# Prepare phase rescheduled: fewer modulation-row pieces, two operand splits moved to GpSimd, PE warm-up matmuls, one stack load deferred to attention

A Trainium2 kernel in raw Bass, reviewed for correctness before it was run.

## The reference

~~~python
import numpy as np
import jax
import jax.numpy as jnp
def _softmax(x, axis=-1):
    return jax.nn.softmax(x, axis=axis)
def _gelu(x):
    return jax.nn.gelu(x, approximate=True)
def _silu(x):
    return jax.nn.silu(x)
def _sigmoid(x):
    return jax.nn.sigmoid(x)
def _layernorm(x, axis=-1, eps=1e-05):
    m = jnp.mean(x, axis=axis, keepdims=True)
    v = jnp.var(x, axis=axis, keepdims=True)
    return (x - m) / jnp.sqrt(v + eps)
def _scatter_add(tgt, idx, src, axis=0):
    return tgt.at[idx].add(src)
def _segment_sum(src, seg, n):
    return jax.ops.segment_sum(src, seg, n)
kernel_name = 'mk_adaln_d1_jaxref_r4_3fd88b'
def setup_inputs(seed: int=0):
    np.random.seed(seed)
    _w = jnp.asarray
    def _L0_attn_setup():
        import jax, jax.numpy as jnp
        import numpy as np
        D_MODEL = 256
        NHEAD = 16
        D_K = D_MODEL // NHEAD
        MAX_REL = 256
        key = jax.random.key(seed)
        ks = jax.random.split(key, 6)
        B, S = (4, 512)
        s = 1.0 / np.sqrt(D_MODEL)
        x = jax.random.normal(ks[0], (B, S, D_MODEL), dtype=jnp.float32)
        W_qkv = jax.random.normal(ks[1], (D_MODEL, 3 * D_MODEL), dtype=jnp.float32) * s
        b_qkv = jnp.zeros((3 * D_MODEL,), dtype=jnp.float32)
        W_out = jax.random.normal(ks[2], (D_MODEL, D_MODEL), dtype=jnp.float32) * s
        b_out = jnp.zeros((D_MODEL,), dtype=jnp.float32)
        rel_bias = jax.random.normal(ks[3], (2 * MAX_REL + 1, NHEAD), dtype=jnp.float32) * 0.02
        return {'x': x, 'W_qkv': W_qkv, 'b_qkv': b_qkv, 'W_out': W_out, 'b_out': b_out, 'rel_bias': rel_bias}
    _L0_attn_in = _L0_attn_setup()
    def _L0_ffn_setup():
        import jax, jax.numpy as jnp
        import numpy as np
        B, S, H, E, K, I = (4, 512, 256, 8, 2, 1024)
        GATE_EPS = 1e-06
        LN_EPS = 1e-05
        key = jax.random.key(seed)
        k0, k1, k2, k3 = jax.random.split(key, 4)
        x = jax.random.normal(k0, (B, S, H), jnp.float32)
        gate_w = jax.random.normal(k1, (E, H), jnp.float32) * np.float32(np.sqrt(2.0 / (H + E)))
        expert_bias = jnp.zeros((E,), jnp.float32)
        w_up = jax.random.normal(k2, (E, I, H), jnp.float32) * np.float32(np.sqrt(2.0 / (H + I)))
        w_down = jax.random.normal(k3, (E, H, I), jnp.float32) * np.float32(np.sqrt(2.0 / (H + I)))
        return {'x': x, 'gate_w': gate_w, 'expert_bias': expert_bias, 'w_up': w_up, 'w_down': w_down}
    _L0_ffn_in = _L0_ffn_setup()
    _L0_c = _w((lambda *s: np.random.randn(*s).astype(np.float32) * 0.05)(8, 256))
    _L0_wmod = _w((lambda *s: np.random.randn(*s).astype(np.float32) * 0.05)(256, 6 * 256) * 256 ** (-0.5))
    _d = {'L0_attn_x': _L0_attn_in['x'], 'L0_attn_W_qkv': _L0_attn_in['W_qkv'], 'L0_attn_b_qkv': _L0_attn_in['b_qkv'], 'L0_attn_W_out': _L0_attn_in['W_out'], 'L0_attn_b_out': _L0_attn_in['b_out'], 'L0_attn_rel_bias': _L0_attn_in['rel_bias'], 'L0_ffn_gate_w': _L0_ffn_in['gate_w'], 'L0_ffn_expert_bias': _L0_ffn_in['expert_bias'], 'L0_ffn_w_up': _L0_ffn_in['w_up'], 'L0_ffn_w_down': _L0_ffn_in['w_down'], 'L0_c': _L0_c, 'L0_wmod': _L0_wmod}
    _x0 = _d['L0_attn_x']
    _d['L0_attn_x'] = jax.random.normal(jax.random.fold_in(jax.random.key(seed), 1), (8, 512, 256), dtype=_x0.dtype)
    del _x0
    return _d
def reference(L0_attn_x, L0_attn_W_qkv, L0_attn_b_qkv, L0_attn_W_out, L0_attn_b_out, L0_attn_rel_bias, L0_ffn_gate_w, L0_ffn_expert_bias, L0_ffn_w_up, L0_ffn_w_down, L0_c, L0_wmod):
    def _L0_attn_ref(x, W_qkv, b_qkv, W_out, b_out, rel_bias):
        import jax, jax.numpy as jnp
        import numpy as np
        D_MODEL = 256
        NHEAD = 16
        D_K = D_MODEL // NHEAD
        MAX_REL = 256
        B, S, D = x.shape
        qkv = x @ W_qkv + b_qkv
        qkv = qkv.reshape(B, S, 3, NHEAD, D_K)
        q, k, v = (qkv[:, :, 0], qkv[:, :, 1], qkv[:, :, 2])
        scores = jnp.einsum('bihd,bjhd->bhij', q, k) / jnp.sqrt(jnp.float32(D_K))
        idxs = jnp.arange(S)
        rel = jnp.clip(idxs[:, None] - idxs[None, :] + MAX_REL, 0, 2 * MAX_REL)
        bias = rel_bias[rel]
        scores = scores + jnp.transpose(bias, (2, 0, 1))[None]
        attn = jax.nn.softmax(scores, axis=-1)
        out = jnp.einsum('bhij,bjhd->bihd', attn, v).reshape(B, S, D)
        return out @ W_out + b_out
    def _L0_ffn_ref(x, gate_w, expert_bias, w_up, w_down):
        import jax, jax.numpy as jnp
        import numpy as np
        B, S, H, E, K, I = (4, 512, 256, 8, 2, 1024)
        GATE_EPS = 1e-06
        LN_EPS = 1e-05
        logits = jnp.einsum('bsh,eh->bse', x, gate_w) + expert_bias
        weights = jax.nn.softmax(logits, axis=-1)
        top_w, top_i = jax.lax.top_k(weights, K)
        top_w = top_w / (jnp.sum(top_w, axis=-1, keepdims=True) + GATE_EPS)
        sparse_w = jnp.sum(jax.nn.one_hot(top_i, E, dtype=weights.dtype) * top_w[..., None], axis=-2)
        out = jnp.zeros_like(x)
        for e in range(E):
            h = jax.nn.gelu(jnp.einsum('bsh,ih->bsi', x, w_up[e]), approximate=False)
            y = jnp.einsum('bsi,hi->bsh', h, w_down[e])
            out = out + sparse_w[..., e:e + 1] * y
        mu = jnp.mean(out, axis=-1, keepdims=True)
        var = jnp.mean(jnp.square(out - mu), axis=-1, keepdims=True)
        out = (out - mu) * jax.lax.rsqrt(var + LN_EPS)
        return out + x
    x = L0_attn_x
    mod = (_silu(L0_c) @ L0_wmod).reshape(L0_c.shape[0], 6, 1, -1)
    sa, ca, ga, sb, cb, gb = (mod[:, 0], mod[:, 1], mod[:, 2], mod[:, 3], mod[:, 4], mod[:, 5])
    ga = (2 * (ga >= 0) - 1) * jnp.maximum(jnp.abs(ga), 0.25)
    gb = (2 * (gb >= 0) - 1) * jnp.maximum(jnp.abs(gb), 0.25)
    h = _layernorm(x, axis=-1) * (1 + ca) + sa
    x = x + ga * _L0_attn_ref(h, L0_attn_W_qkv, L0_attn_b_qkv, L0_attn_W_out, L0_attn_b_out, L0_attn_rel_bias)
    h = _layernorm(x, axis=-1) * (1 + cb) + sb
    x = x + gb * _L0_ffn_ref(h, L0_ffn_gate_w, L0_ffn_expert_bias, L0_ffn_w_up, L0_ffn_w_down)
    return x
_drawn_inputs = setup_inputs
def setup_inputs(seed=0):
    import zlib
    import numpy as np
    out = dict(_drawn_inputs(seed))
    spreads = {'L0_attn_b_qkv': (0.0, 0.1), 'L0_attn_b_out': (0.0, 0.1), 'L0_ffn_expert_bias': (0.0, 0.1)}
    factors = {'L0_attn_rel_bias': 62.397}
    for name, (base, spread) in spreads.items():
        noise = np.random.default_rng([zlib.crc32(name.encode()), seed]).standard_normal(out[name].shape)
        drawn = base * np.exp(spread * noise) if base else spread * noise
        out[name] = jnp.asarray(drawn.astype(out[name].dtype))
    for name, factor in factors.items():
        out[name] = (out[name] * factor).astype(out[name].dtype)
    return out
~~~

## The kernel before

This version passed the check below.

Parts that the change does not touch are left out, as marked.

~~~python
from contextlib import ExitStack
import numpy as np
import concourse.bass as bass
from concourse import mybir
F32 = mybir.dt.float32
BF16 = mybir.dt.bfloat16
I32 = mybir.dt.int32
U32 = mybir.dt.uint32
ALU = mybir.AluOpType
ACT = mybir.ActivationFunctionType
AX = mybir.AxisListType
P = 128
B, S, D = 8, 512, 256
NH, DK = 16, 16
MAXREL = 256
NE, NI = 8, 1024
LN_EPS = 1e-5
GATE_EPS = 1e-6
TB = S // P
DC = D // P
NT = B * TB
ZW = S + (TB - 1) * P
EXT = ZW + P - 1
HALF = NH // 2
NIC = NI // P
PIECES = 2
WN = DC * NI
WC = WN // 2
PARTS = 3
Q_PART = (0, 0, 1, 1, 0, 2)
K_PART = (0, 1, 0, 1, 2, 0)
KS = len(Q_PART) * DK
BIG = 3.0e38
# ... lines 34 to 43 left out
class Choice:
    def __init__(self, nc, ctx):
        def sb(name, shape, dt=F32):
            return ctx.enter_context(nc.sbuf_tensor("h_" + name, shape, dt))
# ... lines 48 to 52 left out
        self.rows_out, self.rest_out = (ctx.enter_context(nc.semaphore("h_rows_out")),
                                        ctx.enter_context(nc.semaphore("h_rest_out")))
class Ahead:
    def __init__(self, nc, ctx, ident, e_bias, h1_in):
        self.ident, self.e_bias = ident, e_bias
        self.tile = ctx.enter_context(nc.sbuf_tensor("s_tile", [P, NH, ZW], F32))
        self.loaded = [ctx.enter_context(nc.semaphore(f"s_loaded{g}")) for g in range(NH // TB)]
        def sb(name, shape, dt=F32):
            return ctx.enter_context(nc.sbuf_tensor("s_" + name, shape, dt))
        def sem(name):
            return ctx.enter_context(nc.semaphore("s_" + name))
# ... lines 64 to 83 left out
    def load_projections(self, engine, w_qkv, b_qkv):
        engine.dma_start(self.wqkv[:, :, :], w_qkv.rearrange("(c p) n -> p c n", p=P)).then_inc(self.w_in, 16)
        engine.dma_start(self.b_col[:, :], b_qkv[0:2 * D].rearrange("(c p) -> p c", p=P),
                         allow_slow_non_contiguous=True).then_inc(self.bq_in, 16)
    def store_parts(self, engine, splits, b, k, k_done):
        of, half = (0 if FOR_NEXT[k][0] == "q" else 1), int(FOR_NEXT[k][1])
        engine.wait_ge(self.split_done, k_done)
        engine.dma_start(splits[bass.ds(b, 1), of, half, :, :, :].rearrange("b s p t -> p (b s) t"),
                         self.parts[:, k % 2, :, :]).then_inc(self.parts_out[k % 2], 16)
    def load_stack(self, engine, splits, b, half):
        for k in range(2):
            engine.wait_ge(self.parts_out[k], b * 32 + half * 16 + 16)
        for stack, of, which in ((self.qs, 0, Q_PART), (self.ks, 1, K_PART)):
            for g, part in enumerate(which):
# ... lines 98 to 115 left out
FOR_NEXT = ("q0", "k0", "q1", "k1", "v0", "v1")
def prepare(nc, ahead, x, c_t, wmod, rel_rev, w_qkv, b_qkv, w_out, b_out, gate_t, expert_bias, mod_rows, ext_rows, splits, h1t):
    with ExitStack() as ctx:
        def sb(name, shape, dt=F32):
            return ctx.enter_context(nc.sbuf_tensor("a_" + name, shape, dt))
        def sem(name):
            return ctx.enter_context(nc.semaphore("a_" + name))
# ... lines 123 to 139 left out
        ps_mod = ctx.enter_context(nc.psum_tensor("a_ps_mod", [P, 512], F32))
        ps_col = ctx.enter_context(nc.psum_tensor("a_ps_col", [P, 512], F32))
        ps_t = ctx.enter_context(nc.psum_tensor("a_ps_t", [P, 2, DC, S], F32))
        ps_q = ctx.enter_context(nc.psum_tensor("a_ps_q", [P, 2, S], F32))
# ... lines 144 to 146 left out
        exp_done, one_done, rec_done, silu_done = sem("exp_done"), sem("one_done"), sem("rec_done"), sem("silu_done")
        cols_done, mod_ready, rows_copied, rows_step, rows_done = (
            sem("cols_done"), sem("mod_ready"), sem("rows_copied"), sem("rows_step"), sem("rows_done"))
        cols_ready, ext_done, ext_stored, rows_stored = sem("cols_ready"), sem("ext_done"), sem("ext_stored"), sem("rows_stored")
        stats_done, mv_done, rstd_done, less_done, xh_done = (
            sem("stats_done"), sem("mv_done"), sem("rstd_done"), sem("less_done"), sem("xh_done"))
        t_done, h_dve, h_act = sem("t_done"), sem("h_dve"), sem("h_act")
        bq_scaled, projected, qk_out, v_out = sem("bq_scaled"), sem("projected"), sem("qk_out"), sem("v_out")
        h_out = [sem("h_out0"), sem("h_out1")]
        MOD_AFTER = (3, 4, 5)
        block = ctx.enter_context(nc.Block())
        def h1_of(b):
            return ahead.h1 if b == 0 else ht[:, b % 2, :, :]
        def stores_of_slot(b):
            return (b - 1) // 2 * 16 if b > 0 else 0
        @block.sync
        def _(sp):
            def load_x(b):
                sp.dma_start(xt[:, b * TB:(b + 1) * TB, :], x[b, :, :].rearrange("(t p) d -> p t d", p=P)).then_inc(x_in[b], 16)
            sp.dma_start(ct[:, :, :], c_t.rearrange("(c p) b -> p c b", p=P)).then_inc(c_in, 16)
            load_x(0)
            sp.dma_start(wm[:, :, :], wmod.rearrange("(c p) n -> p c n", p=P)).then_inc(wm_in, 16)
            sp.dma_start(ext[:, MAXREL - 1:3 * MAXREL], rel_rev).then_inc(rel_in, 16)
            ahead.load_projections(sp, w_qkv, b_qkv)
# ... lines 171 to 174 left out
            sp.wait_ge(ext_stored, 16)
            ahead.load(sp, ext_rows, 0)
            ahead.load_weights(sp, w_qkv, b_qkv, w_out, b_out, gate_t, expert_bias)
            for k in range(2):
                ahead.store_parts(sp, splits, 0, k, k + 1)
            ahead.load_stack(sp, splits, 0, 0)
            ahead.load(sp, ext_rows, 1)
            for k in range(2, 4):
                ahead.store_parts(sp, splits, 0, k, k + 1)
            ahead.load_stack(sp, splits, 0, 1)
            sp.wait_ge(rows_done, 1)
            sp.dma_start(mod_rows, rows[:, :]).then_inc(rows_stored, 16)
            sp.wait_ge(rows_stored, 16)
        @block.gpsimd
        def _(pool):
            make_identity(pool, ident, zeroed, ident_ready)
            pool.memset(power[:, :], -0.5).then_inc(power_set, 1)
            pool.memset(flip[:, :], 0.0).then_inc(flip_zeroed, 1)
            pool.wait_ge(flip_zeroed, 1)
# ... lines 194 to 199 left out
            def deviations(b):
                at = slice(b * TB, (b + 1) * TB)
                pool.wait_ge(mv_done, (b + 1) * TB)
                pool.tensor_scalar(rstd[:, at], mv[:, at, 1], LN_EPS, None, ALU.add).then_inc(eps_added, 1)
                pool.wait_ge(eps_added, b + 1)
                pool.tensor_tensor(rstd[:, at], rstd[:, at], power[:, :], ALU.pow).then_inc(rstd_done, 1)
            def store_h(b):
                pool.wait_ge(h_dve, b + 1)
                pool.wait_ge(h_act, b + 1)
                pool.dma_start(h1t[b, :, :, :], ht[:, b % 2, :, :]).then_inc(h_out[b % 2], 16)
            def move_v(half):
                pool.tensor_copy(v[:, :, half * HALF:(half + 1) * HALF, 0:DK],
                                 ahead.v_next[:, :, half * P:(half + 1) * P].rearrange("p t (h d) -> p t h d", d=DK)).then_inc(ahead.v_moved, 1)
            for b in range(4):
                deviations(b)
            for b in range(1, B):
                store_h(b)
                if b + 3 < B:
                    deviations(b + 3)
                if b == 3:
                    pool.wait_ge(ones_set, 1)
                    pool.wait_ge(v_out, 2)
                    for half in range(2):
                        move_v(half)
                    pool.wait_ge(h_out[1], 16)
                    pool.dma_start(ahead.h1[:, :, :], h1t[1, :, :, :]).then_inc(ahead.h1_in, 16)
            pool.wait_ge(h_out[0], 16 * (B // 2 - 1))
            pool.wait_ge(h_out[1], 16 * (B // 2))
        @block.scalar
        def _(act):
            def normal(b):
                act.wait_ge(less_done, b + 1)
                for t in range(b * TB, (b + 1) * TB):
                    act.activation(xt[:, t, :], xt[:, t, :], ACT.Identity, bias=less[:, t:t + 1], scale=rstd[:, t:t + 1]
                                   ).then_inc(xh_done, 1)
            def modulate(b):
                act.wait_ge(t_done, b + 1)
                act.wait_ge(cols_ready, 2)
                at_least(act, h_out[b % 2], stores_of_slot(b))
                act.activation(h1_of(b)[:, 1, :], ps_t[:, b % 2, 1, :], ACT.Identity, bias=shift[:, 1, b:b + 1],
                               scale=scale[:, 1, b:b + 1]).then_inc(h_act, 1)
            def project_out(k):
                act.wait_ge(projected, k + 1)
                at_least(act, ahead.split_done, k - 1)
                ahead.project_out(act, FOR_NEXT[k], ps_q[:, k % 2, :]).then_inc(qk_out, 1)
            def copy_rows(j):
                act.wait_ge(mod_ready, j + 1)
                act.activation(rows[:, j * 512:(j + 1) * 512], ps_mod[0:B, :], ACT.Copy).then_inc(rows_copied, 1)
            act.wait_ge(c_in, 16)
            act.activation(ct_e[:, :, :], ct[:, :, :], ACT.Exp, scale=-1.0).then_inc(exp_done, 1)
            normal(0)
            normal(1)
            modulate(0)
            act.wait_ge(bq_scaled, 1)
            for k in range(2):
                project_out(k)
            normal(2)
            modulate(1)
            for k in range(2, 4):
                project_out(k)
            for b in range(3, B):
                normal(b)
                modulate(b - 1)
                if b in MOD_AFTER:
                    copy_rows(MOD_AFTER.index(b))
            modulate(B - 1)
        @block.vector
        def _(dve):
            def moments(b):
                tiles = range(b * TB, (b + 1) * TB)
                dve.wait_ge(x_in[b], 16)
                for t in tiles:
                    dve.bn_stats(stats[:, t, :], xt[:, t, :]).then_inc(stats_done, 1)
                for t in tiles:
                    dve.wait_ge(stats_done, t + 1)
                    dve.bn_aggr(mv[:, t, :], stats[:, t, :]).then_inc(mv_done, 1)
            def offsets(b):
                at = slice(b * TB, (b + 1) * TB)
                dve.wait_ge(rstd_done, b + 1)
                dve.scalar_tensor_tensor(out=less[:, at], in0=mv[:, at, 0], scalar=-1.0, in1=rstd[:, at],
                                         op0=ALU.mult, op1=ALU.mult).then_inc(less_done, 1)
            def modulate(b):
                dve.wait_ge(t_done, b + 1)
                at_least(dve, h_out[b % 2], stores_of_slot(b))
                dve.tensor_scalar(h1_of(b)[:, 0, :], ps_t[:, b % 2, 0, :], scale[:, 0, b:b + 1], shift[:, 0, b:b + 1],
                                  ALU.mult, ALU.add).then_inc(h_dve, 1)
            def split(k):
                out, rest = ahead.parts[:, k % 2, :, :], ahead.rest
                dve.wait_ge(qk_out, k + 1)
                if k > 1:
                    dve.wait_ge(ahead.parts_out[k % 2], 16)
                dve.tensor_copy(out[:, 0, :], ahead.qf[:, k % 2, :]).then_inc(ahead.split_step, 1)
                dve.wait_ge(ahead.split_step, k * 3 + 1)
                dve.tensor_tensor(rest[:, :], ahead.qf[:, k % 2, :], out[:, 0, :], ALU.subtract).then_inc(ahead.split_step, 1)
                dve.wait_ge(ahead.split_step, k * 3 + 2)
                dve.tensor_copy(out[:, 1, :], rest[:, :]).then_inc(ahead.split_step, 1)
                dve.wait_ge(ahead.split_step, k * 3 + 3)
                dve.tensor_tensor(out[:, 2, :], rest[:, :], out[:, 1, :], ALU.subtract).then_inc(ahead.split_done, 1)
                dve.wait_ge(ahead.split_done, k + 1)
            def values(j):
                dve.wait_ge(projected, 4 + j + 1)
                dve.wait_ge(ahead.const_in, 48)
                dve.tensor_tensor(ahead.v_next[:, 2 * j:2 * j + 2, :], ps_q[:, j, :].rearrange("p (t n) -> p t n", n=D),
                                  ahead.b_v[:, :].unsqueeze(1).to_broadcast([P, 2, D]), ALU.add).then_inc(v_out, 1)
            dve.wait_ge(exp_done, 1)
            dve.tensor_scalar(ct_e[:, :, :], ct_e[:, :, :], 1.0, None, ALU.add).then_inc(one_done, 1)
            dve.wait_ge(one_done, 1)
            dve.reciprocal(ct_e[:, :, :], ct_e[:, :, :]).then_inc(rec_done, 1)
            dve.wait_ge(rec_done, 1)
            dve.tensor_tensor(silu[:, :, :], ct[:, :, :], ct_e[:, :, :], ALU.mult).then_inc(silu_done, 1)
            moments(0)
            dve.wait_ge(rel_in, 16)
            dve.tensor_copy(ext[:, 0:MAXREL - 1], ext[:, MAXREL - 1:MAXREL].to_broadcast([NH, MAXREL - 1])).then_inc(ext_done, 1)
            dve.tensor_copy(ext[:, 3 * MAXREL:EXT], ext[:, 3 * MAXREL - 1:3 * MAXREL].to_broadcast([NH, EXT - 3 * MAXREL])).then_inc(ext_done, 1)
            offsets(0)
            dve.wait_ge(cols_done, 1)
            dve.tensor_copy(shift[:, :, :], ps_col[:, 0:DC * B]).then_inc(cols_ready, 1)
            dve.tensor_scalar(scale[:, :, :], ps_col[:, DC * B:2 * DC * B], 1.0, None, ALU.add).then_inc(cols_ready, 1)
            dve.wait_ge(ahead.bq_in, 16)
            dve.tensor_scalar(ahead.b_col[:, 0:2], ahead.b_col[:, 0:2], DK ** -0.5, None, ALU.mult).then_inc(bq_scaled, 1)
            moments(1)
            offsets(1)
            dve.wait_ge(cols_ready, 2)
            modulate(0)
            moments(2)
            split(0)
            offsets(2)
            moments(3)
            split(1)
            modulate(1)
            offsets(3)
            moments(4)
            for j in range(2):
                values(j)
            modulate(2)
            offsets(4)
            moments(5)
            modulate(3)
            offsets(5)
            moments(6)
            split(2)
            modulate(4)
            offsets(6)
            moments(7)
            split(3)
            modulate(5)
            offsets(7)
            modulate(6)
            modulate(7)
            dve.wait_ge(rows_copied, 3)
            for k, g in enumerate((2, 5)):
                dve.tensor_scalar(sgn[:, k, :], rows[:, g * D:(g + 1) * D], 0.0, 2.0, ALU.is_ge, ALU.mult).then_inc(rows_step, 1)
            for k, g in enumerate((1, 4)):
                dve.tensor_scalar(rows[:, g * D:(g + 1) * D], rows[:, g * D:(g + 1) * D], 1.0, None, ALU.add).then_inc(rows_step, 1)
            dve.wait_ge(rows_step, 4)
            dve.tensor_scalar(sgn[:, :, :], sgn[:, :, :], -1.0, None, ALU.add).then_inc(rows_step, 1)
            dve.wait_ge(rows_step, 5)
            for k, g in enumerate((2, 5)):
                dve.tensor_tensor(rows[:, g * D:(g + 1) * D], rows[:, g * D:(g + 1) * D], sgn[:, k, :], ALU.mult).then_inc(rows_step, 1)
            dve.wait_ge(rows_step, 7)
            for k, g in enumerate((2, 5)):
                last = dve.scalar_tensor_tensor(out=rows[:, g * D:(g + 1) * D], in0=rows[:, g * D:(g + 1) * D], scalar=0.25,
                                                in1=sgn[:, k, :], op0=ALU.max, op1=ALU.mult)
            last.then_inc(rows_done, 1)
        @block.tensor
        def _(pe):
            def turn(b):
                pe.wait_ge(xh_done, (b + 1) * TB)
                at_least(pe, h_dve, b - 1)
                at_least(pe, h_act, b - 1)
                for c in range(DC):
                    for t in range(TB):
                        mm = pe.transpose(ps_t[:, b % 2, c, t * P:(t + 1) * P], xt[:, b * TB + t, c * P:(c + 1) * P], ident[:, :])
                mm.then_inc(t_done, 1)
            def project(k):
                name = FOR_NEXT[k]
                if name[0] == "v":
                    pe.wait_ge(qk_out, k - 1)
                    for t in range(2):
                        for c in range(DC):
# ... lines 380 to 383 left out
                    at_least(pe, qk_out, k - 1)
                    col = ("q0", "q1", "k0", "k1").index(name) * P
                    for c in range(DC):
                        mm = pe.matmul(ps_q[:, k % 2, :], ahead.wqkv[:, c, col:col + P], ahead.h1[:, c, :],
                                       start=(c == 0), stop=(c == DC - 1))
                mm.then_inc(projected, 1)
            def mod(j):
                at_least(pe, rows_copied, j)
                for c in range(DC):
                    mm = pe.matmul(ps_mod[0:B, :], silu[:, c, :], wm[:, c, j * 512:(j + 1) * 512],
                                   start=(c == 0), stop=(c == DC - 1))
                mm.then_inc(mod_ready, 1)
            pe.wait_ge(silu_done, 1)
            pe.wait_ge(wm_in, 16)
            for j in range(2 * DC):
                for c in range(DC):
                    mm = pe.matmul(ps_col[:, j * B:(j + 1) * B], wm[:, c, j * P:(j + 1) * P], silu[:, c, :],
                                   start=(c == 0), stop=(c == DC - 1))
            mm.then_inc(cols_done, 1)
            pe.wait_ge(ident_ready, 1)
            turn(0)
            pe.wait_ge(ahead.w_in, 16)
            pe.wait_ge(h_dve, 1)
            pe.wait_ge(h_act, 1)
            for k in range(2):
                project(k)
            turn(1)
            for k in range(2, 4):
                project(k)
            turn(2)
            for k in range(4, 6):
# ... lines 415 to 419 left out
USES = ((1, "q0"), (2, "k0"), (3, "back3"), (4, "turn0"), (5, "turn1"), (6, "out0"), (7, "back0"), (8, "out1"),
        (9, "q1"), (10, "k1"), (11, "back1"), (12, "v0"), (13, "v1"), (14, "rows0"), (14.5, "rows1"), (15, "back2"),
        (15.5, "logits"))
FROM_BEFORE = ("back3", "turn0", "turn1", "out0", "out1", "rows0", "rows1", "logits")
def attention(nc, ahead, choice, x, h1t, mod_rows, ext_rows, splits, w_up_t, w_down_t, w_parts, rest_rows, h2_rows, sums):
    GROUPS = NH // TB
    BY_POOL = TB // 2
    with ExitStack() as ctx:
        def sb(name, shape, dt=F32):
            return ctx.enter_context(nc.sbuf_tensor("b_" + name, shape, dt))
        def sem(name):
            return ctx.enter_context(nc.semaphore("b_" + name))
# ... lines 432 to 450 left out
        ps_s = ctx.enter_context(nc.psum_tensor("b_ps_s", [P, 2, S], F32))
        ps_t = ctx.enter_context(nc.psum_tensor("b_ps_t", [P, TB, S], F32))
        ps_o = ctx.enter_context(nc.psum_tensor("b_ps_o", [P, S], F32))
        ps_m = ctx.enter_context(nc.psum_tensor("b_ps_m", [P, S], F32))
# ... lines 455 to 479 left out
        ALL_USES = uses_before(B - 1, "last") + len(uses_of("last"))
# ... lines 481 to 483 left out
        PE_ENDS = ("turn0", "back", "turn1a", "turn1b", "out0", "out1", "out2", "out3",
                   "rows00", "rows01", "rows10", "rows11", "logits")
        DVE_ENDS = ("ont0", "on", "ont1b", "rows0", "rows1", "scaled", "rest", "logits")
# ... lines 487 to 497 left out
        def _(sp):
# ... lines 499 to 537 left out
            def load_last():
                sp.wait_ge(v_moved, B * 2)
                sp.wait_ge(used, uses_before(B - 1, "last"))
                sp.dma_start(x_last[:, :, :], x[B - 1, :, :].rearrange("(t p) d -> p t d", p=P)).then_inc(last_in, 16)
                sp.dma_start(mod_last, mod_rows[B - 1:B, 3 * D:6 * D].to_broadcast([P, 3 * D])).then_inc(last_in, 16)
                sp.wait_ge(freed, use(B - 1, "last", "out1") + 1)
                sp.wait_ge(gab_done, B - 1)
                sp.dma_start(ga[:, :], mod_rows[B - 1:B, 2 * D:3 * D].to_broadcast([P, D])).then_inc(last_in, 16)
            def batch(b, kind):
                if kind != "first":
                    load_x(b - 1, uses_before(b, kind) - 1)
                if kind == "first":
                    sp.wait_ge(h1_in, 16)
                    for group in range(2, GROUPS):
                        ahead.load(sp, ext_rows, group)
                load_pieces(b, 0)
                if kind != "last":
                    for k in range(2):
                        ahead.store_parts(sp, splits, b + 1, k, (b + 1) * 4 + k + 1)
                store_pieces(b, 0)
                load_pieces(b, 1)
                if kind == "last":
# ... lines 560 to 579 left out
            store_h2(B - 1)
            sp.wait_ge(dve_end, by_dve("rest"))
            sp.wait_ge(rest_done, B * 2 - 1)
            sp.dma_start(rest_rows[B - 1, :, :].rearrange("(t p) d -> p t d", p=P), gated[:, :, :]).then_inc(rest_out, 16)
# ... lines 584 to 586 left out
        def _(pool):
# ... lines 588 to 596 left out
            def split_high(k, done, reads):
                at_least(pool, freed, reads)
                at_least(pool, parts_out[k % 2], (done - k % 2) * 8)
                apart(pool, pool_passed)
                pool.tensor_copy(parts[:, k % 2, 0, :], qf[:, k % 2, :]).then_inc(split_step, 1)
                pool.wait_ge(split_step, done * 3 + 1)
                pool.tensor_tensor(rest[:, :], qf[:, k % 2, :], parts[:, k % 2, 0, :], ALU.subtract).then_inc(split_step, 1)
            def split_low(k, done):
                pool.wait_ge(split_step, done * 3 + 2)
                apart(pool, pool_passed)
                pool.tensor_copy(parts[:, k % 2, 1, :], rest[:, :]).then_inc(split_step, 1)
                pool.wait_ge(split_step, done * 3 + 3)
                pool.tensor_tensor(parts[:, k % 2, 2, :], rest[:, :], parts[:, k % 2, 1, :], ALU.subtract).then_inc(split_done, 1)
            def piece_high(b, n):
                i = n % 2
# ... lines 612 to 615 left out
            def piece_low(b, n):
                i = n % 2
                pool.wait_ge(w_high, b * 4 + n + 1)
                pool.tensor_tensor(w_split[:, i, 1, :], w_raw[:, i, :], w_split[:, i, 0, :], ALU.subtract).then_inc(w_low, 1)
            def residual(b, j):
                if j == 0:
# ... lines 622 to 654 left out
            def deviation(b):
                pool.wait_ge(mv_done, (b + 1) * TB)
                at_least(pool, h2_done, b * TB)
                apart(pool, pool_passed)
                pool.tensor_scalar(rstd[:, :], mv[:, :, 1], LN_EPS, None, ALU.add).then_inc(eps_added, 1)
                pool.wait_ge(eps_added, b + 1)
                pool.tensor_tensor(rstd[:, :], rstd[:, :], power[:, :], ALU.pow).then_inc(rstd_done, 1)
# ... lines 662 to 739 left out
        def _(act):
# ... lines 741 to 752 left out
            def turn_out(c, at):
                act.wait_ge(used, at + 1)
                act.activation(ont[:, c, :], ps_m[:, :], ACT.Copy).then_inc(freed, 1)
            def outputs(g, at):
                act.wait_ge(weighed, g * TB + TB)
                at_least(act, used, at)
                act.activation(ot[:, :], ps_o[:, :], ACT.Copy).then_inc(ot_out, 1)
            def read_shared(b, n, kind):
                for m, u in uses_of(kind):
# ... lines 762 to 787 left out
            act.wait_ge(used, ALL_USES)
            act.activation(ot[:, :], ps_o[:, :], ACT.Copy).then_inc(ot_out, 1)
            act.wait_ge(pe_end, by_pe("turn1a"))
            act.activation(ont[:, 1, 0:S // 2], ps_s[:, 1, 0:S // 2], ACT.Copy).then_inc(act_end, 1)
            for j in range(2):
                at = slice(j * S // 2, (j + 1) * S // 2)
                act.wait_ge(pe_end, by_pe(f"rows{j}0"))
                act.activation(ont[:, 0, at], row_bank(j, 0), ACT.Copy).then_inc(act_end, 1)
        @block.vector
        def _(dve):
# ... lines 798 to 837 left out
            def centre(b, ts):
# ... lines 839 to 841 left out
                for t in ts:
                    dve.scalar_tensor_tensor(out=xb[:, t, :], in0=gated[:, t, :], scalar=mv[:, t, 0:1], in1=mod[:, D:2 * D],
                                             op0=ALU.subtract, op1=ALU.mult).then_inc(centred, 1)
            def normal(b, ts):
                dve.wait_ge(rstd_done, b + 1)
# ... lines 847 to 856 left out
            def largest(b):
                for t in range(b * TB, (b + 1) * TB):
                    dve.max(top[:, t, :], logits[:, t, :]).then_inc(topped, 1)
            def largest_at(b, ts):
                dve.wait_ge(topped, (b + 1) * TB)
# ... lines 862 to 939 left out
            for j in range(2):
                at = slice(j * S // 2, (j + 1) * S // 2)
                dve.wait_ge(pe_end, by_pe(f"rows{j}1"))
                dve.tensor_copy(ont[:, 1, at], row_bank(j, 1)).then_inc(dve_end, 1)
            mod = mod_last[:, 2 * D:3 * D].unsqueeze(1).to_broadcast([P, 2, D])
# ... lines 945 to 955 left out
        def _(pe):
            def score(b, n, t):
# ... lines 958 to 960 left out
                pe.matmul(ps_s[:, t % 2, :], qs[:, half, m, t * P:(t + 1) * P], ks[:, half, m, :],
                          start=True, stop=True).then_inc(scored, 1)
            def turn_scores(h, m, pair):
                at_least(pe, exped, (h - 1) * 2 + pair + 1)
# ... lines 965 to 1096 left out
            for t in range(TB):
                pe.matmul(ps_t[:, t, 0:D], ont[:, 1, t * P:(t + 1) * P], wo[:, 1, :], start=False, stop=True).then_inc(pe_end, 1)
            for j in range(2):
                pe.wait_ge(h2_done, (B - 1) * TB + 2 * j + 2)
# ... lines 1101 to 1104 left out
            for j in range(2):
                pe.wait_ge(act_end, j + 2)
                pe.wait_ge(dve_end, by_dve(f"rows{j}"))
                for t in (2 * j, 2 * j + 1):
                    for c in range(DC):
# ... lines 1110 to 1112 left out
TT = 2
ROWS = TT * P
MAX_TILES = 2 * B * S // ROWS + NE - 1
STEPS = B * S // ROWS
RUN_TILES = MAX_TILES
LAST = RUN_TILES - 1
assert RUN_TILES % 2 == 1
TABLE = RUN_TILES + 2
SPARE = 2
SLOT, LOADED = range(2)
# ... lines 1123 to 1126 left out
class Kept:
    def __init__(self, nc, ctx):
        def sb(name, shape, dt=F32):
            return ctx.enter_context(nc.sbuf_tensor("k_" + name, shape, dt))
        self.rest = sb("rest", [P, NT, D])
        self.gb = sb("gb", [P, B, D])
        self.w_ready = [ctx.enter_context(nc.semaphore(f"k_w_ready{slot}")) for slot in range(2)]
# ... lines 1134 to 1141 left out
        self.x_in = [ctx.enter_context(nc.semaphore(f"k_x_in{slot}")) for slot in range(2)]
        self.wu = sb("wu", [P, 2, PIECES, DC, NI], BF16)
        self.wd = sb("wd", [P, 2, PIECES, NIC, D], BF16)
def route(nc, kept, choice, rest_rows, mod_rows, w_parts, gate_rows, h2_rows):
    FILLS = TABLE * TT
    AT_ONCE = 8
    with ExitStack() as ctx:
        def sb(name, shape, dt=F32):
            return ctx.enter_context(nc.sbuf_tensor("c_" + name, shape, dt))
        def sem(name):
            return ctx.enter_context(nc.semaphore("c_" + name))
# ... lines 1153 to 1183 left out
        GROUPS = 2 * NT // AT_ONCE
# ... lines 1185 to 1192 left out
        ps_f = ctx.enter_context(nc.psum_tensor("c_ps_f", [P, 512], F32))
        ps_r = ctx.enter_context(nc.psum_tensor("c_ps_r", [P, 2, NT, 2 * NE], F32))
# ... lines 1195 to 1204 left out
        def _(sp):
# ... lines 1206 to 1209 left out
            sp.wait_ge(choice.rest_out, 16 * B)
            sp.dma_start(kept.rest[:, :, :], rest_rows.rearrange("b (t p) d -> p (b t) d", p=P)).then_inc(kept_in, 16)
            sp.dma_start(kept.gb[:, :, :], mod_rows[:, 5 * D:6 * D].unsqueeze(0).to_broadcast([P, B, D])).then_inc(kept_in, 16)
            sp.wait_ge(gates_out, 16)
            sp.wait_ge(kept_in, 32)
        @block.gpsimd
        def _(pool):
# ... lines 1217 to 1224 left out
            for i in range(TT):
                pool.tensor_scalar(junk[:, i:i + 1], place_in[:, :], float(B * S + i * P), None, ALU.add).then_inc(consts_ready, 1)
            pool.tensor_copy(place[:, :], place_in[:, :]).then_inc(consts_ready, 1)
            pool.tensor_copy(nums[:, :], ints[:, :]).then_inc(consts_ready, 1)
# ... lines 1229 to 1247 left out
        def _(dve):
# ... lines 1249 to 1261 left out
            dve.tensor_tensor(both[:, :, :], hot[:, 0, :, :], hot[:, 1, :, :], ALU.add).then_inc(hot_done, 1)
            dve.tensor_tensor(weights[:, :, :], logits[:, :, :], top[:, :, 0:1].to_broadcast([P, NT, NE]), ALU.subtract).then_inc(shifted, 1)
            dve.tensor_tensor(per_tok[:, 0, :], top[:, :, 1], top[:, :, 0], ALU.subtract).then_inc(shifted, 1)
            dve.wait_ge(ranked, 1)
            link(dve.tensor_copy(run[:, 0, :, :], ps_r[:, 1, :, 0:NE]))
# ... lines 1267 to 1299 left out
            for g in range(GROUPS):
# ... lines 1301 to 1306 left out
                dve.tensor_tensor(fill_by[:, g, 0, :, :], hot_fill[:, g, :, :],
                                  codes[:, at].unsqueeze(1).to_broadcast([P, FILLS, AT_ONCE]), ALU.mult).then_inc(hot_rows, 1)
                dve.tensor_scalar(fill_by[:, g, 1, :, :], hot_fill[:, g, :, :], place[:, :], None, ALU.mult).then_inc(hot_rows, 1)
            dve.wait_ge(tokens_found, 1)
            link(dve.tensor_copy(found[:, :, :], ps_f[:, 0:2 * FILLS]))
# ... lines 1312 to 1314 left out
            link(dve.tensor_tensor(source[:, 1, :], source[:, 1, :], source[:, 0, :], ALU.add))
            dve.tensor_scalar(kept.tokens[:, :], source[:, 1, :], -1.0, 0.0, ALU.add, ALU.max).then_inc(tokens_set, 1)
            dve.tensor_scalar(kept.scattered[:, :], filled[:, NE - 1:NE], 16.0 * TT, None, ALU.mult)
            link(dve.tensor_scalar(kept.filled[:, :], filled[:, :], 1.0, None, ALU.add))
# ... lines 1319 to 1352 left out
def experts(nc, kept, ident, w_parts, h2_rows, gate_rows, sums, out):
    BANKS = 4
    with ExitStack() as ctx:
        def sb(name, shape, dt=F32):
            return ctx.enter_context(nc.sbuf_tensor("d_" + name, shape, dt))
        def sem(name):
            return ctx.enter_context(nc.semaphore("d_" + name))
# ... lines 1360 to 1367 left out
        ps_x = ctx.enter_context(nc.psum_tensor("d_ps_x", [P, 2, DC * ROWS], F32))
        ps_u = ctx.enter_context(nc.psum_tensor("d_ps_u", [P, BANKS, 512], F32))
        ps_y = ctx.enter_context(nc.psum_tensor("d_ps_y", [P, TT, 512], F32))
# ... lines 1371 to 1386 left out
        BY_DVE = TB // 2
# ... lines 1388 to 1415 left out
        def _(pool):
# ... lines 1417 to 1434 left out
            def scatter(t, u):
# ... lines 1436 to 1439 left out
                for i in range(TT):
                    pool.indirect_dma_start(sums, bass.IndirectOffsetOnAxis(ap=places[:, u, 0, i:i + 1], axis=0),
                                            yo[:, u, i, :], None, compute_op=ALU.add).then_inc(y_out, 16)
            def step(t, u):
                if not is_last(t):
# ... lines 1445 to 1454 left out
            def deviations(b):
                at = slice(b * TB, (b + 2) * TB)
                pool.wait_ge(mv_done, (b + 2) * TB)
                pool.tensor_scalar(rstd[:, at], mv[:, at, 1], LN_EPS, None, ALU.add).then_inc(eps_added, 1)
                pool.wait_ge(eps_added, b // 2 + 1)
                pool.tensor_tensor(rstd[:, at], rstd[:, at], power[:, :], ALU.pow).then_inc(rstd_done, 1)
            def finish(b):
                at = slice(b * TB + BY_DVE, (b + 1) * TB)
                pool.wait_ge(normal, (b + 1) * (TB - BY_DVE))
                pool.tensor_tensor(y[:, at, :], y[:, at, :], kept.rest[:, at, :], ALU.add).then_inc(done_pool, 1)
            for b in range(0, B, 2):
                deviations(b)
# ... lines 1467 to 1470 left out
        def _(act):
# ... lines 1472 to 1475 left out
            def result(t, u):
# ... lines 1477 to 1479 left out
                for i in range(TT):
                    act.activation(yo[:, u, i, :], ps_y[:, i, 0:D], ACT.Copy, scale=gates[:, u, i:i + 1]).then_inc(y_ready, 1)
            def step(t, u):
                for j in range(BANKS // 2):
# ... lines 1484 to 1490 left out
            def scale(b):
                act.wait_ge(rstd_done, b // 2 + 1)
                for t in range(b * TB + BY_DVE, (b + 1) * TB):
                    act.wait_ge(centred, t + 1)
                    act.activation(y[:, t, :], y[:, t, :], ACT.Copy, scale=rstd[:, t:t + 1]).then_inc(normal, 1)
            for b in range(B):
                scale(b)
        @block.vector
        def _(dve):
            def split_x(t, u):
# ... lines 1501 to 1503 left out
                dve.wait_ge(x_high, t + 1)
                dve.tensor_tensor(xp[:, u, 1, :], ps_x[:, u, :], xp[:, u, 0, :], ALU.subtract).then_inc(x_split, 1)
            def step(t, u):
                if not is_last(t):
                    split_x(t + 1, 1 - u)
                at_least(dve, downed, t)
                for j in range(BANKS):
# ... lines 1511 to 1513 left out
                    dve.wait_ge(g_high, t * BANKS + j + 1)
                    dve.tensor_tensor(gp[:, u, 1, at], g[:, j, :], gp[:, u, 0, at], ALU.subtract).then_inc(g_split, 1)
            split_x(0, 0)
            by_tiles(dve, step)
# ... lines 1518 to 1545 left out
        def _(pe):
# ... lines 1547 to 1553 left out
            PRODUCTS = ((0, 0), (0, 1), (1, 0))
# ... lines 1555 to 1595 left out
def adaln_block(nc, x, w_qkv, b_qkv, w_out, b_out, rel_rev, gate_t, expert_bias, w_up_t, w_down_t, c_t, wmod, out):
    def scratch(name, shape, dt=F32):
        return nc.dram_tensor(name, shape, dt, kind="Internal").ap()
# ... lines 1599 to 1607 left out
    with ExitStack() as ctx:
        choice = Choice(nc, ctx)
        ident = ctx.enter_context(nc.sbuf_tensor("ident", [P, P], F32))
        h1_in = ctx.enter_context(nc.semaphore("h1_in"))
# ... lines 1612 to 1619 left out
def kernel(**inputs):
# ... lines 1621 to 1640 left out
    for name, value in given.items():
        value = _np.ascontiguousarray(value)
        arrays[f"in_{name}"] = value
        args[name] = nc.dram_tensor(f"in_{name}", value.shape, mybir.dt.from_np(value.dtype), kind="ExternalInput").ap()
    out = nc.dram_tensor("out", (B, S, D), F32, kind="ExternalOutput").ap()
# ... lines 1646 to 1649 left out
~~~

## The change

The change shortens the critical path of the prepare phase. Dummy bf16 matmuls on a zeroed tile keep the PE clock warm before the first real work and between the first transpose and the projections. The row form of the modulation is computed only for columns 512 to 1535, because the shift and scale of the first layernorm already come from `ps_col`. Splits 2 and 3 move from VectorE to GpSimd, the row arithmetic runs before the last two modulations, and the second stack load is issued at the start of attention.

~~~diff
--- before.py
+++ after.py
@@ -152,9 +152,12 @@
             sem("stats_done"), sem("mv_done"), sem("rstd_done"), sem("less_done"), sem("xh_done"))
         t_done, h_dve, h_act = sem("t_done"), sem("h_dve"), sem("h_act")
         bq_scaled, projected, qk_out, v_out = sem("bq_scaled"), sem("projected"), sem("qk_out"), sem("v_out")
         h_out = [sem("h_out0"), sem("h_out1")]
-        MOD_AFTER = (3, 4, 5)
+        MOD_AFTER = (3, 4)
+        WARM_FIRST, WARM_NEXT = 20, 6
+        idle = sb("idle", [P, S], BF16)
+        idle_set = sem("idle_set")
         block = ctx.enter_context(nc.Block())
         def h1_of(b):
             return ahead.h1 if b == 0 else ht[:, b % 2, :, :]
         def stores_of_slot(b):
@@ -180,9 +183,8 @@
             ahead.load_stack(sp, splits, 0, 0)
             ahead.load(sp, ext_rows, 1)
             for k in range(2, 4):
                 ahead.store_parts(sp, splits, 0, k, k + 1)
-            ahead.load_stack(sp, splits, 0, 1)
             sp.wait_ge(rows_done, 1)
             sp.dma_start(mod_rows, rows[:, :]).then_inc(rows_stored, 16)
             sp.wait_ge(rows_stored, 16)
         @block.gpsimd
@@ -209,14 +211,28 @@
                 pool.dma_start(h1t[b, :, :, :], ht[:, b % 2, :, :]).then_inc(h_out[b % 2], 16)
             def move_v(half):
                 pool.tensor_copy(v[:, :, half * HALF:(half + 1) * HALF, 0:DK],
                                  ahead.v_next[:, :, half * P:(half + 1) * P].rearrange("p t (h d) -> p t h d", d=DK)).then_inc(ahead.v_moved, 1)
+            def split(k):
+                out, rest = ahead.parts[:, k % 2, :, :], ahead.rest
+                pool.wait_ge(qk_out, k + 1)
+                pool.wait_ge(ahead.parts_out[k % 2], 16)
+                pool.wait_ge(ahead.split_done, k)
+                pool.tensor_copy(out[:, 0, :], ahead.qf[:, k % 2, :]).then_inc(ahead.split_step, 1)
+                pool.wait_ge(ahead.split_step, k * 3 + 1)
+                pool.tensor_tensor(rest[:, :], ahead.qf[:, k % 2, :], out[:, 0, :], ALU.subtract).then_inc(ahead.split_step, 1)
+                pool.wait_ge(ahead.split_step, k * 3 + 2)
+                pool.tensor_copy(out[:, 1, :], rest[:, :]).then_inc(ahead.split_step, 1)
+                pool.wait_ge(ahead.split_step, k * 3 + 3)
+                pool.tensor_tensor(out[:, 2, :], rest[:, :], out[:, 1, :], ALU.subtract).then_inc(ahead.split_done, 1)
             for b in range(4):
                 deviations(b)
             for b in range(1, B):
                 store_h(b)
                 if b + 3 < B:
                     deviations(b + 3)
+                if b in (3, 4):
+                    split(b - 1)
                 if b == 3:
                     pool.wait_ge(ones_set, 1)
                     pool.wait_ge(v_out, 2)
                     for half in range(2):
@@ -243,14 +259,14 @@
                 at_least(act, ahead.split_done, k - 1)
                 ahead.project_out(act, FOR_NEXT[k], ps_q[:, k % 2, :]).then_inc(qk_out, 1)
             def copy_rows(j):
                 act.wait_ge(mod_ready, j + 1)
-                act.activation(rows[:, j * 512:(j + 1) * 512], ps_mod[0:B, :], ACT.Copy).then_inc(rows_copied, 1)
+                act.activation(rows[:, (j + 1) * 512:(j + 2) * 512], ps_mod[0:B, :], ACT.Copy).then_inc(rows_copied, 1)
             act.wait_ge(c_in, 16)
             act.activation(ct_e[:, :, :], ct[:, :, :], ACT.Exp, scale=-1.0).then_inc(exp_done, 1)
             normal(0)
+            modulate(0)
             normal(1)
-            modulate(0)
             act.wait_ge(bq_scaled, 1)
             for k in range(2):
                 project_out(k)
             normal(2)
@@ -258,11 +274,11 @@
             for k in range(2, 4):
                 project_out(k)
             for b in range(3, B):
                 normal(b)
+                if b - 2 in MOD_AFTER:
+                    copy_rows(MOD_AFTER.index(b - 2))
                 modulate(b - 1)
-                if b in MOD_AFTER:
-                    copy_rows(MOD_AFTER.index(b))
             modulate(B - 1)
         @block.vector
         def _(dve):
             def moments(b):
@@ -300,8 +316,25 @@
                 dve.wait_ge(projected, 4 + j + 1)
                 dve.wait_ge(ahead.const_in, 48)
                 dve.tensor_tensor(ahead.v_next[:, 2 * j:2 * j + 2, :], ps_q[:, j, :].rearrange("p (t n) -> p t n", n=D),
                                   ahead.b_v[:, :].unsqueeze(1).to_broadcast([P, 2, D]), ALU.add).then_inc(v_out, 1)
+            def make_rows():
+                dve.wait_ge(rows_copied, 2)
+                for k, g in enumerate((2, 5)):
+                    dve.tensor_scalar(sgn[:, k, :], rows[:, g * D:(g + 1) * D], 0.0, 2.0, ALU.is_ge, ALU.mult).then_inc(rows_step, 1)
+                for g in (4,):
+                    dve.tensor_scalar(rows[:, g * D:(g + 1) * D], rows[:, g * D:(g + 1) * D], 1.0, None, ALU.add).then_inc(rows_step, 1)
+                dve.wait_ge(rows_step, 3)
+                dve.tensor_scalar(sgn[:, :, :], sgn[:, :, :], -1.0, None, ALU.add).then_inc(rows_step, 1)
+                dve.wait_ge(rows_step, 4)
+                for k, g in enumerate((2, 5)):
+                    dve.tensor_tensor(rows[:, g * D:(g + 1) * D], rows[:, g * D:(g + 1) * D], sgn[:, k, :], ALU.mult).then_inc(rows_step, 1)
+                dve.wait_ge(rows_step, 6)
+                for k, g in enumerate((2, 5)):
+                    last = dve.scalar_tensor_tensor(out=rows[:, g * D:(g + 1) * D], in0=rows[:, g * D:(g + 1) * D], scalar=0.25,
+                                                    in1=sgn[:, k, :], op0=ALU.max, op1=ALU.mult)
+                last.then_inc(rows_done, 1)
+            dve.memset(idle[:, :], 0.0).then_inc(idle_set, 1)
             dve.wait_ge(exp_done, 1)
             dve.tensor_scalar(ct_e[:, :, :], ct_e[:, :, :], 1.0, None, ALU.add).then_inc(one_done, 1)
             dve.wait_ge(one_done, 1)
             dve.reciprocal(ct_e[:, :, :], ct_e[:, :, :]).then_inc(rec_done, 1)
@@ -317,11 +350,11 @@
             dve.tensor_scalar(scale[:, :, :], ps_col[:, DC * B:2 * DC * B], 1.0, None, ALU.add).then_inc(cols_ready, 1)
             dve.wait_ge(ahead.bq_in, 16)
             dve.tensor_scalar(ahead.b_col[:, 0:2], ahead.b_col[:, 0:2], DK ** -0.5, None, ALU.mult).then_inc(bq_scaled, 1)
             moments(1)
-            offsets(1)
             dve.wait_ge(cols_ready, 2)
             modulate(0)
+            offsets(1)
             moments(2)
             split(0)
             offsets(2)
             moments(3)
@@ -336,32 +369,16 @@
             moments(5)
             modulate(3)
             offsets(5)
             moments(6)
-            split(2)
             modulate(4)
             offsets(6)
             moments(7)
-            split(3)
             modulate(5)
             offsets(7)
+            make_rows()
             modulate(6)
             modulate(7)
-            dve.wait_ge(rows_copied, 3)
-            for k, g in enumerate((2, 5)):
-                dve.tensor_scalar(sgn[:, k, :], rows[:, g * D:(g + 1) * D], 0.0, 2.0, ALU.is_ge, ALU.mult).then_inc(rows_step, 1)
-            for k, g in enumerate((1, 4)):
-                dve.tensor_scalar(rows[:, g * D:(g + 1) * D], rows[:, g * D:(g + 1) * D], 1.0, None, ALU.add).then_inc(rows_step, 1)
-            dve.wait_ge(rows_step, 4)
-            dve.tensor_scalar(sgn[:, :, :], sgn[:, :, :], -1.0, None, ALU.add).then_inc(rows_step, 1)
-            dve.wait_ge(rows_step, 5)
-            for k, g in enumerate((2, 5)):
-                dve.tensor_tensor(rows[:, g * D:(g + 1) * D], rows[:, g * D:(g + 1) * D], sgn[:, k, :], ALU.mult).then_inc(rows_step, 1)
-            dve.wait_ge(rows_step, 7)
-            for k, g in enumerate((2, 5)):
-                last = dve.scalar_tensor_tensor(out=rows[:, g * D:(g + 1) * D], in0=rows[:, g * D:(g + 1) * D], scalar=0.25,
-                                                in1=sgn[:, k, :], op0=ALU.max, op1=ALU.mult)
-            last.then_inc(rows_done, 1)
         @block.tensor
         def _(pe):
             def turn(b):
                 pe.wait_ge(xh_done, (b + 1) * TB)
@@ -389,11 +406,16 @@
                 mm.then_inc(projected, 1)
             def mod(j):
                 at_least(pe, rows_copied, j)
                 for c in range(DC):
-                    mm = pe.matmul(ps_mod[0:B, :], silu[:, c, :], wm[:, c, j * 512:(j + 1) * 512],
+                    mm = pe.matmul(ps_mod[0:B, :], silu[:, c, :], wm[:, c, (j + 1) * 512:(j + 2) * 512],
                                    start=(c == 0), stop=(c == DC - 1))
                 mm.then_inc(mod_ready, 1)
+            def warm(n):
+                for _ in range(n):
+                    pe.matmul(ps_mod[:, :], idle[:, 0:P], idle[:, :], start=True, stop=True)
+            pe.wait_ge(idle_set, 1)
+            warm(WARM_FIRST)
             pe.wait_ge(silu_done, 1)
             pe.wait_ge(wm_in, 16)
             for j in range(2 * DC):
                 for c in range(DC):
@@ -401,8 +423,9 @@
                                    start=(c == 0), stop=(c == DC - 1))
             mm.then_inc(cols_done, 1)
             pe.wait_ge(ident_ready, 1)
             turn(0)
+            warm(WARM_NEXT)
             pe.wait_ge(ahead.w_in, 16)
             pe.wait_ge(h_dve, 1)
             pe.wait_ge(h_act, 1)
             for k in range(2):
@@ -546,8 +569,9 @@
             def batch(b, kind):
                 if kind != "first":
                     load_x(b - 1, uses_before(b, kind) - 1)
                 if kind == "first":
+                    ahead.load_stack(sp, splits, 0, 1)
                     sp.wait_ge(h1_in, 16)
                     for group in range(2, GROUPS):
                         ahead.load(sp, ext_rows, group)
                 load_pieces(b, 0)
~~~

## The check

The check is the build for the chip, then a run in the instruction-level simulator with its race detector on. The run must end, and the outputs must be finite and agree with the reference within bounds. The ways it can end:

A. it passes
B. a data race: two accesses to the same memory (SBUF, PSUM or DRAM) that nothing orders, a PSUM bank conflict among them
C. a semaphore race: a wait that different increments can meet, or an increment or clear that is not ordered with a wait and can change what the wait sees
D. deadlock or hang: instructions wait on each other for ever, whether the build finds the cycle, the simulator stops, or the run times out
E. NaN or inf turns up in an output or on the way
F. wrong values: finite, but they differ from the reference by more than the check allows
G. a read of memory that was never written or still holds another tile's data, or an access out of bounds
H. the build refuses the kernel: no space, an operand or instruction that the hardware rules do not allow, or a check of the builder such as low-precision accumulation
I. the chip stops the program with an error

## The review, before the run

**`rows` (highest risk).** Before the change, three `copy_rows` trips wrote columns 0:512, 512:1024 and 1024:1536. Now `MOD_AFTER = (3, 4)` gives j = 0, 1, and ACT writes `rows[:, (j + 1) * 512:(j + 2) * 512]`, which is columns 512:1536.

`make_rows` touches g = 2, 4 and 5 only, so it adds nothing below column 512. No visible writer of columns 0:512 remains. The elided lines are unchanged, and had no reason to initialise a tile that was fully written before.

The store still reads the whole tile: `sp.dma_start(mod_rows, rows[:, :])`. `rows` is a raw SBUF tensor of the first phase, so 8 × 512 fp32 values leave SBUF unwritten, which means NaN in the simulator.

The visible readers of `mod_rows` take 2D:3D, 3D:6D and 5D:6D, all at or above column 512. The output values would therefore be right. Whether the check passes depends on whether the simulator objects to the DMA's own source read. No line closes this.

**Split handover, DVE to GpSimd.**
- DVE runs k = 0, 1, leaving `split_step` at 6 and `split_done` at 2.
- Pool waits `split_done >= k` before its first increment, then waits 7, 8, 9 and 10, 11, 12. No two engines' increments can meet one wait.
- `parts[:, k % 2]` reuse is held by `parts_out[k % 2] >= 16`. The next store of that slot needs `split_done` 3 or 4, so 16 is unambiguous.
- `rest` is protected by `split_done`. `qf` reuse is protected by ACT's `at_least(act, ahead.split_done, k - 1)`.
- Final counts 12 and 4 match what attention expects. The dropped trailing wait is covered by sp's `store_parts(..., 3, 4)`.

**Deadlock trace.**
- ACT `modulate(0)` before `normal(1)` needs `t_done` 1 and `cols_ready` 2; neither depends on `normal(1)`.
- DVE `offsets(1)` after `modulate(0)` is likewise free of a cycle.
- `copy_rows(0)` at b = 5 needs `mod_ready` 1. By the MOD_AFTER pairing, PE gives that after `turn(3)`.
- `mod(1)` waits `rows_copied` 1, which follows `normal(5)`. That needs `offsets(5)`, which sits after DVE `modulate(3)` and needs `t_done` 4.
- `copy_rows(1)` follows `normal(6)`. `make_rows` follows `offsets(7)`, so `less_done` 7 is already there.
- Pool `split(2)` comes after `store_h(3)` and `deviations(6)`. It needs `qk_out` 3, `parts_out[0]` 16 and `split_done` 2, none of which needs later pool work.
- `deviations(7)` then needs `h_dve` and `h_act` 5, which are reachable.

**`rows_step`.** 2 + 1 = 3, +1 = 4, +2 = 6; the waits are 3, 4, 6. `rows_copied >= 2` matches two copies.

**`mod` indices.** `wm` columns reach (1 + 2) * 512 = 1536, which is in bounds.

**Warm-up.** `idle` is memset and ordered by `idle_set`. `ps_mod` is one bank that PE alone writes before `mod(0)`, which restarts with `start=(c == 0)`. ACT reads it only after `mod_ready`. Zeros are finite and no accumulation leaks.

**Deferred `load_stack(sp, splits, 0, 1)`.** It waits for `parts_out[k] >= 32`, and both stores were already issued in prepare. The load was asynchronous across the block boundary before, so attention must already wait on its completion.

**Space.** `idle` adds 1 KiB per partition and one semaphore. A rough sum for prepare is about 205 KiB, under the roughly 208 KiB usable per the Trainium skill's SBUF page. PSUM stays at 8 banks.

**GpSimd operands.** `qf`, `parts` and `rest` are all SBUF, and attention's pool already runs the same mixed-dtype ops.

Least trust: `sp.dma_start(mod_rows, rows[:, :])`, which still copies the third of the tile that nothing writes any more.

Chances: A 0.32, B 0.03, C 0.02, D 0.02, E 0.20, F 0.01, G 0.37, H 0.02, I 0.01.

Forecast: G

## The result

The version read memory that it had not written, or went out of bounds.

~~~text
RuntimeError: Attempt to read data for sbuf tensor a_rows (id: 34) accessed memory that's partially uninitialized
~~~

## The repair

A later version passed the same check. Against the failing version:

~~~diff
--- before.py
+++ after.py
@@ -179,19 +179,19 @@
             ahead.load(sp, ext_rows, 0)
             ahead.load_weights(sp, w_qkv, b_qkv, w_out, b_out, gate_t, expert_bias)
             for k in range(2):
                 ahead.store_parts(sp, splits, 0, k, k + 1)
             ahead.load_stack(sp, splits, 0, 0)
             ahead.load(sp, ext_rows, 1)
             for k in range(2, 4):
                 ahead.store_parts(sp, splits, 0, k, k + 1)
             sp.wait_ge(rows_done, 1)
-            sp.dma_start(mod_rows, rows[:, :]).then_inc(rows_stored, 16)
+            sp.dma_start(mod_rows[:, 2 * D:], rows[:, 2 * D:]).then_inc(rows_stored, 16)
             sp.wait_ge(rows_stored, 16)
         @block.gpsimd
         def _(pool):
             make_identity(pool, ident, zeroed, ident_ready)
             pool.memset(power[:, :], -0.5).then_inc(power_set, 1)
             pool.memset(flip[:, :], 0.0).then_inc(flip_zeroed, 1)
             pool.wait_ge(flip_zeroed, 1)
             pool.affine_select(out=flip[:, :], in_=flip[:, :], compare_op=ALU.not_equal, fill=1.0, base=1 - P,
                                pattern=[[1, P]], channel_multiplier=1).then_inc(ident_ready, 1)
~~~

## Why

**The lines.** Before the change, ACT's `copy_rows` ran three times and filled `rows` in three pieces of 512 columns: 0:512, 512:1024 and 1024:1536. The change cuts `MOD_AFTER` to `(3, 4)`. It also shifts the destination to `rows[:, (j + 1) * 512:(j + 2) * 512]`.

With j = 0 and 1, ACT now writes columns 512:1024 and 1024:1536 only. The matching shift in `mod(j)` keeps values and columns aligned, so what is written is right.

VectorE does not fill the gap. `make_rows` works in place on g = 2, 4 and 5, which are columns 512:768, 1024:1280 and 1280:1536. All of them lie in the part that ACT has written. The old add of 1.0 for g = 1 (columns 256:512) was dropped along with the piece that fed it.

The store was left as it was: `sp.dma_start(mod_rows, rows[:, :])`.

**The order of events.** SP waits for `rows_done`, which follows both copies and all of the row arithmetic. That wait is met, so this is not a question of order. The DMA then reads all 1536 columns of 8 partitions.

Of these, 1024 columns were written and 512 never were. That is 8 × 512 fp32 values, or 16 KiB out of 48 KiB. The message fits: the `sb` of `prepare` puts `"a_"` before a tile's name, so `a_rows` is `rows`, and the access is "partially uninitialized".

The message does not name the instruction. Every other visible read of `rows` stays inside 512:1536, so of the printed reads only the store mixes written and unwritten bytes.

**The repair.** One line changes:

`sp.dma_start(mod_rows[:, 2 * D:], rows[:, 2 * D:]).then_inc(rows_stored, 16)`

2 * D is 512, so the source is now exactly the written range and the destination is the matching columns. The semaphore and its wait are unchanged. That version passed the same check, which ties the failure to this line.

This is a cure and does not merely silence the check. The bytes without a value are no longer read or passed on. They were not needed either: the first layernorm's shift and scale come from `ps_col`, and the printed readers of `mod_rows` take `2 * D:3 * D`, `3 * D:6 * D` and `5 * D:6 * D`. Zeroing the first 512 columns of `rows` would also end the read of unwritten memory, but would still move data that nobody uses (not run).

**What has nothing to do with it.** The repair leaves the rest of the change in place, and the whole then passes:
- splits 2 and 3 on GpSimd;
- the warm-up matmuls on `idle` into `ps_mod`;
- the moved `modulate(0)` and `offsets(1)`;
- the earlier `make_rows` with its new counts;
- the stack load moved into attention.

**Not settled.** The first 512 columns of `mod_rows` in DRAM are no longer written by this store. That nothing reads them rests on the printed readers and on the passing run, because some lines of the kernel are left out.

## On a chip

Probably no harm to the output: a chip's DMA would copy whatever bytes lie in the first 512 columns of `rows` into columns of `mod_rows` that no printed line reads, costing 16 KiB of useless traffic. This rests on the code and on the repaired version passing without those columns; no chip run is shown.

## The review in hindsight

The forecast was right in letter and in place. The deciding step was to write out the destination of `copy_rows` for each remaining trip, giving columns 512:1536, and then to compare that range with the unchanged `sp.dma_start(mod_rows, rows[:, :])`. Listing the readers of `mod_rows` separately kept two questions apart: whether the result would be wrong, and whether the read itself was legal.

The 0.20 on E needs a word. The review showed that every visible reader of `mod_rows` starts at or above column 512, so the unwritten values had no visible route to an output. But E also covers a NaN on the way, and a DMA allowed to read would have carried the simulator's NaN into `mod_rows`, so that share was not unfounded. Its doubt about whether the simulator objects to a DMA's own source read was real, and the run settled it: the read was refused.

The other points it cleared, among them the split handover, the `rows_step` counts and the deferred stack load, are borne out. All of that code stayed in the version that passed.

## What to carry to other kernels

When a change makes a producer fill only part of a tile, look for every consumer that still takes the whole tile with `[:, :]`, stores to DRAM included. Write out the written column range from the loop indices and compare it with each read range. Here a read of unwritten bytes failed the check although no printed reader uses the copied values later. Before narrowing the consumer on both source and destination to match, check that nothing downstream reads the columns that are no longer stored.
